# A change to a kernel

A Trainium2 kernel in Tile. Each change is traced through the code before it is run; then its result is given, and at the end why.

## The inputs

The reference program's inputs, by name, type and shape:

~~~text
x: float32 [64, 32, 256]
itok_B_1_198: int32 [64]
itok_B_0_7: int32 [64]
itok_B_0_6: int32 [64]
itok_B_0_15: int32 [64]
L0_cond_weights: float32 [200, 32, 32]
L0_attn_Wq: float32 [2048, 256]
L0_attn_Wk: float32 [2048, 256]
L0_attn_Wv: float32 [2048, 256]
L0_attn_Wg: float32 [2048, 256]
L0_attn_Wo: float32 [256, 2048]
L0_attn_Ws1: float32 [16, 256]
L0_attn_Ws2: float32 [1024, 16]
L0_attn_bs2: float32 [1024]
L0_attn_g_norm_weight: float32 [128]
L0_cond2_Wg: float32 [256, 1024]
L0_cond2_Wu: float32 [256, 1024]
L0_cond2_Wd: float32 [1024, 256]
L0_cond2_Ag: float32 [8, 256, 16]
L0_cond2_Bg: float32 [8, 16, 1024]
L0_cond2_Au: float32 [8, 256, 16]
L0_cond2_Bu: float32 [8, 16, 1024]
L0_cond2_Ad: float32 [8, 1024, 16]
L0_cond2_Bd: float32 [8, 16, 256]
L0_ffn_w1: float32 [682, 256]
L0_ffn_w3: float32 [682, 256]
L0_ffn_w2: float32 [256, 682]
L1_cond_W: float32 [256, 256]
L1_cond_A: float32 [8, 16, 256]
L1_cond_Bm: float32 [8, 256, 16]
L1_cond_scalings: float32 [8]
L1_attn_W_qkv: float32 [256, 768]
L1_attn_b_qkv: float32 [768]
L1_attn_W_dense: float32 [256, 256]
L1_attn_b_dense: float32 [256]
L1_cond2_W: float32 [16, 256, 256]
L1_cond2_b: float32 [16, 256]
L1_ffn_w_gate_up: float32 [1408, 256]
L1_ffn_w_down: float32 [256, 704]
~~~

## The kernel

This version passes the check below. Parts that the changes do not touch are left out, as marked.

~~~python
from contextlib import ExitStack
import numpy as np
import concourse.bass as bass
import concourse.tile as tile
from concourse import mybir
from concourse._compat import with_exitstack
F32 = mybir.dt.float32
I32 = mybir.dt.int32
AF = mybir.ActivationFunctionType
ALU = mybir.AluOpType
AX = mybir.AxisListType
P = 128
B = 64
T = 32
D = 256
NG = 16
ROUND = 12582912.0
_CONST = {}
_NCONST = 0
for _name, _n in (
    ("ident", 128), ("pair", 64), ("cos", 32), ("sin", 32), ("cos4", 4),
    ("sin4", 4), ("causal", 32), ("blk4", 4), ("blk8", 8), ("quad", 4), ("own8", 8), ("odd", 2), ("p_mod32", 1), ("p", 1), ("p_mod16", 1),
# ... lines 23 to 26 left out
_IDX = {"cond_tok": (0, 16), "lora": (16, 80), "lora2": (80, 144), "expert": (144, 208), "expert_tok": (208, 224)}
_NIDX = 224
# ... lines 29 to 32 left out
    def put(name, a):
        lo, hi = _CONST[name]
        c[:, lo:hi] = np.asarray(a, f).reshape(P, hi - lo)
    same = p[:, None] // T == p[None, :] // T
# ... lines 37 to 73 left out
):
    nc = tc.nc
    MULT, ADD, SUB, MAX, MIN = ALU.mult, ALU.add, ALU.subtract, ALU.max, ALU.min
    ctx.enter_context(tc.manual_schedule())
    keep = ctx.enter_context(tc.tile_pool(name="keep", bufs=1))
    psum = ctx.enter_context(tc.tile_pool(name="psum", bufs=8, space=bass.MemoryType.PSUM))
    def bank():
        return psum.tile([P, 512], F32, tag="ps", name="ps")
    ct = keep.tile([P, _NCONST], F32, tag="ct", name="ct")
    it = keep.tile([P, _NIDX], I32, tag="it", name="it")
    nc.sync.dma_start(out=it[:, :16], in_=idxs[:, :16])
    nc.scalar.dma_start(out=ct, in_=consts)
    def const(name):
        lo, hi = _CONST[name]
        return ct[:, lo:hi]
    ident = const("ident")
    xq = [keep.tile([P, 2, D], F32, tag=f"x{q}", name=f"x{q}") for q in range(8)]
    def load_x(first, last):
        for q in range(first, last):
            nc.sync.dma_start(
                out=xq[q], in_=x_in[q * 256 : (q + 1) * 256, :].rearrange("(g p) f -> p g f", p=P)
            )
    load_x(0, 2)
    xg = [xq[g // 2][:, g % 2, :] for g in range(NG)]
    itf = keep.tile([P, _NIDX], F32, tag="itf", name="itf")
    def idx(name, of=itf):
        lo, hi = _IDX[name]
        return of[:, lo:hi]
    cidx = keep.tile([P, NG], I32, tag="cidx", name="cidx")
    nc.vector.tensor_copy(idx("cond_tok"), idx("cond_tok", it))
    nc.vector.tensor_scalar(cidx, idx("cond_tok"), 32.0, const("p_mod32"), MULT, ADD)
    scal = keep.tile([P, 1], F32, tag="scal", name="scal")
    gnwt = keep.tile([P, 1], F32, tag="gnwt", name="gnwt")
    ones = keep.tile([P, P], F32, tag="ones", name="ones")
    mhalf = keep.tile([P, 8], F32, tag="mhalf", name="mhalf")
    eidx = keep.tile([P, B], I32, tag="eidx", name="eidx")
    aidx = keep.tile([P, B], I32, tag="aidx", name="aidx")
    bidx = keep.tile([P, 32], I32, tag="bidx", name="bidx")
    bidf = keep.tile([P, 32], F32, tag="bidf", name="bidf")
    didx = keep.tile([P, 8], I32, tag="didx", name="didx")
    didf = keep.tile([P, 8], F32, tag="didf", name="didf")
    lidx = keep.tile([P, 8], I32, tag="lidx", name="lidx")
    lidf = keep.tile([P, 8], F32, tag="lidf", name="lidf")
    fold = keep.tile([P, P], F32, tag="fold", name="fold")
    def small_tables():
# ... lines 119 to 127 left out
        of_pair = keep.tile([P, 32, 2], F32, tag="m6", name="of_pair")
# ... lines 129 to 134 left out
        own = keep.tile([P, 8, 8], F32, tag="m6", name="own")
# ... lines 136 to 142 left out
        of_chunk = keep.tile([P, 8, 8], F32, tag="m6", name="of_chunk")
# ... lines 144 to 149 left out
    slots = ctx.enter_context(tc.tile_pool(name="slots", bufs=10))
    def slot(name, shape):
        return slots.tile(shape, F32, tag="slot", name=name)
    kept = ctx.enter_context(tc.tile_pool(name="kept", bufs=1))
    f1 = kept.tile([P, 2, 768], F32, tag="f1", name="f1")
    f3 = kept.tile([P, 2, 768], F32, tag="f3", name="f3")
    f2w = kept.tile([P, 6, D], F32, tag="f2w", name="f2w")
    f13 = kept.tile([P, 2, P], F32, tag="f13", name="f13")
    guT = kept.tile([P, 2, 1408], F32, tag="guT", name="guT")
    dnT = kept.tile([P, 6, D], F32, tag="dnT", name="dnT")
    def largest(s, r, v):
        nc.vector.tensor_reduce(s, v, AX.X, MAX, apply_absolute_value=True)
        nc.vector.tensor_scalar(s, s, 1.0 / 127.0, 1e-8, MULT, MAX)
        nc.vector.reciprocal(r, s)
    def rounded(v, s, r):
        nc.vector.tensor_scalar(v, v, r, ROUND, MULT, ADD)
        nc.vector.tensor_scalar(v, v, ROUND, 127.0, SUB, MIN)
        nc.vector.tensor_scalar(v, v, -127.0, s, MAX, MULT)
    def prepare(pool):
        for t, src in ((f1, f1T), (f3, f3T), (f2w, f2T)):
            nc.scalar.dma_start(out=t, in_=src.rearrange("(c p) f -> p c f", p=P))
        nc.gpsimd.memset(dnT[:64, 5, :], 0.0)
        rows = [(wgu[k * P : (k + 1) * P, :], D) for k in range(11)]
        rows += [(wdown[k * P : (k + 1) * P, :], 704) for k in range(2)]
        tiles = {}
        def load_row(k):
            if k < len(rows):
                src, n = rows[k]
                t = pool.tile([P, n], F32, tag=f"row{n}", name=f"row{n}", bufs=2 if n == D else 1)
                nc.scalar.dma_start(out=t, in_=src)
                tiles[k] = t
        for t in (f1, f3, f2w):
            flat = t.rearrange("p c f -> p (c f)")
            part = pool.tile([P, 1], F32, tag="part", name="part")
# ... lines 184 to 188 left out
            s = pool.tile([P, 1], F32, tag="tsc", name="tsc")
            nc.vector.tensor_scalar(s, ps[:, :1], 1.0 / (682 * 256), None, MULT)
            r = pool.tile([P, 1], F32, tag="trc", name="trc")
# ... lines 192 to 203 left out
        for k, (_, n) in enumerate(rows):
            t = tiles.pop(k)
            s = pool.tile([P, 1], F32, tag="qs", name="qs")
            r = pool.tile([P, 1], F32, tag="qr", name="qr")
# ... lines 208 to 228 left out
            if k != 10:
                load_row(k + 2 if k < 10 else k + 1)
    def load(to, src):
        nc.sync.dma_start(out=to, in_=src)
        return to
    mlp = {}
    def load_mlp(part):
        if part == 0:
            for i in range(2):
                mlp["ag", i] = slot(f"ag{i}", [P, 1024])
            mlp["la"] = mlp["ag", 0][:, 768:].rearrange("p (j c i) -> p j c i", j=4, c=2)
            mlp["lbt"] = mlp["ag", 1][:, 768:]
        names = {0: (("cgt", 0), ("cut", 0), ("bx", 0)), 1: (("bx", 1), ("cgt", 1)), 2: (("cut", 1), ("cdt", 0))}
        for key in names.get(part, (("cdt", 1),)):
            name, i = key
            if name == "bx":
                mlp[key] = slot(f"bx{i}", [P, 1024])
                continue
            if name == "cdt":
                mlp[key] = load(
                    slot(f"cdt{i}", [P, 4, D]), cd[i * 512 : (i + 1) * 512, :].rearrange("(c p) f -> p c f", p=P)
                )
            else:
                src = cg if name == "cgt" else cu
                mlp[key] = load(
                    slot(f"{name}{i}", [P, 2, 512]),
                    src[:, i * 512 : (i + 1) * 512].rearrange("(p c) f -> p c f", c=2),
                )
    dram = ctx.enter_context(tc.tile_pool(name="dram", bufs=1, space=bass.MemoryType.DRAM))
    alora = dram.tile([8 * P, 192], F32, tag="alora", name="alora")
    blora = dram.tile([4 * P, 4 * P], F32, tag="blora", name="blora")
    alin = dram.tile([8 * P, 32], F32, tag="alin", name="alin")
    blin = dram.tile([P, D], F32, tag="blin", name="blin")
    own_in = dram.tile([8 * P, D], F32, tag="own_in", name="own_in")
    own_out = dram.tile([8 * P, D], F32, tag="own_out", name="own_out")
    def staged():
        return first.tile([P, D], F32, tag="sg", name="staged", bufs=2)
# ... lines 266 to 283 left out
    def tabulate():
        def ways_in(table, src, lo, rows):
            to = table.rearrange("(a p) v -> p a v", p=P)
            with nc.allow_non_contiguous_dma(reason="ranks of an adapter"):
                nc.sync.dma_start(
                    out=to[:, :, lo : lo + 16], in_=src[rows, :].rearrange("p (a i) -> p a i", i=16)
                )
        def every_other(k):
            return slice(k, D, 2)
# ... lines 293 to 299 left out
        yield
        for i, src in enumerate((ag, au)):
            for k in range(2):
                ways_in(alora, src, k * 32 + i * 16, every_other(k))
            yield
        for k in range(8):
            ways_in(alora, ad, 64 + k * 16, slice(k * P, (k + 1) * P))
            if k % 2:
                yield
        for half in range(2):
            for i, src in enumerate((bg, bu)):
                rows = slice((2 * half + i) * P, (2 * half + i + 1) * P)
                nc.sync.dma_start(
                    out=blora[rows, :].rearrange("p (k f) -> p k f", k=4),
                    in_=src.rearrange("p (k half f) -> p half k f", k=4, half=2)[:, half, :, :],
                )
                yield
    first = ctx.enter_context(tc.tile_pool(name="first", bufs=1))
    chunks = [{} for _ in range(8)]
    def two(ap):
        return ap.rearrange("p (g f) -> p g f", g=2)
    def turned(of, name, pool, bufs=None, groups=(0, 1), to=None):
        ps = bank()
        for gi in groups:
            for c in range(2):
                nc.tensor.transpose(
                    ps[:, c * 256 + gi * P : c * 256 + (gi + 1) * P], of(gi, c), ident
                )
        t = pool.tile([P, 2, 256], F32, tag=name, name=name, bufs=bufs) if to is None else to
        cols = slice(groups[0] * P, (groups[-1] + 1) * P)
        nc.scalar.copy(t[:, :, cols], ps.rearrange("p (c t) -> p c t", c=2)[:, :, cols])
        return t
    def of_batch(m, ch):
        return m[:, ch * 8 : ch * 8 + 8].unsqueeze(2).to_broadcast([P, 8, T])
    def by_batch(ap):
        return ap.rearrange("p (b t) -> p b t", t=T)
    def tokens_in(ch):
        c = chunks[ch]
        third = ch % 3 == 2
        c["xT"] = turned(
            lambda gi, k: xq[ch][:, gi, :].rearrange("p (i two) -> p two i", two=2)[:, k, :],
            "xT3" if third else "xT", w if third else first, 1 if third else 2,
        )
    def tokens_back(ch):
        ps = bank()
        for gi in range(2):
            for k in range(2):
                nc.tensor.transpose(
                    ps[:, gi * 256 + k * P : gi * 256 + (k + 1) * P],
                    chunks[ch]["xT"][:, k, gi * P : (gi + 1) * P], ident,
                )
        nc.scalar.copy(
            xq[ch].rearrange("p g (i two) -> p g two i", two=2), ps.rearrange("p (g two i) -> p g two i", g=2, two=2)
        )
    def gather(to, table, at, held):
        if held:
            row = first.tile([P, 1], I32, tag="at", name="at", bufs=16)
            nc.vector.tensor_copy(row, at)
            at = row
        nc.gpsimd.indirect_dma_start(
            out=to, out_offset=None, in_=table, in_offset=bass.IndirectOffsetOnAxis(ap=at, axis=0)
        )
    def way_in(b):
        return mlp["ag", b // 4][:, b % 4 * 192 : (b % 4 + 1) * 192]
    def fetch_in(ch, b, held=True):
        gather(way_in(b), alora, aidx[:, ch * 8 + b : ch * 8 + b + 1], held)
    def way_out(j):
        return mlp["bx", j // 2][:, j % 2 * 512 : (j % 2 + 1) * 512]
    def fetch_out(ch, j, held=True):
        gather(way_out(j), blora, bidx[:, ch * 4 + j : ch * 4 + j + 1], held)
    def fetch_down(ch, held=True):
        gather(bdt, bd, didx[:, ch : ch + 1], held)
    def fetch_linear(ch):
        rows = slice(ch * P, (ch + 1) * P)
        load(mlp["la"].rearrange("p j c i -> p (j c i)"), own_in[rows, :])
        load(mlp["lbt"], own_out[rows, :])
    def adapters_in(ch):
# ... lines 377 to 387 left out
        c["u1"] = u1 = first.tile([P, 2, 4, T], F32, tag="sg", name="u1", bufs=2)
# ... lines 389 to 392 left out
    def adapters_spread(ch):
# ... lines 394 to 398 left out
        u = first.tile([P, 2, 256], F32, tag="u", name="u")
# ... lines 400 to 404 left out
        c["hT"] = first.tile([P, 8, 256], F32, tag="hT", name="hT")
    def gate_up(ch, k):
        c = chunks[ch]
        part = slice(k % 4 * P, (k % 4 + 1) * P)
        ps = bank()
        c["gu", k] = ps
        for i, name in enumerate(("cgt", "cut")):
            for j in range(2):
                nc.tensor.matmul(
                    ps[:, i * 256 : (i + 1) * 256], lhsT=mlp[name, k // 4][:, j, part],
                    rhs=c["xT"][:, j, :], start=(i == 0 and j == 0), stop=False,
                )
    def gate_up_adapters(ch, g):
# ... lines 418 to 429 left out
        for b, ps in enumerate(banks):
            sg = first.tile([P, 256], F32, tag="sg", name="sg", bufs=2)
            nc.scalar.activation(sg, ps[:, :256], AF.Silu)
            nc.vector.tensor_tensor(c["hT"][:, 4 * g + b, :], ps[:, 256:], sg, MULT)
    def pair_down(ch):
        for gi in range(2):
            nc.scalar.copy(
                adp[:, :, :, gi, :],
                mlp["ag", gi][:, :768].rearrange("p (r v) -> p r v", r=4)[:, :, 64:].rearrange(
                    "p r (k i) -> p r k i", k=8
                ),
            )
# ... lines 442 to 456 left out
    def down(ch):
# ... lines 458 to 470 left out
        yT = big.tile([P, 2, 256], F32, tag="yT", name="yT")
        nc.scalar.copy(yT.rearrange("p c t -> p (c t)"), ps)
        c["yT"] = yT
        c["gT"] = first.tile([P, 8, 256], F32, tag="hT", name="gT")
        nc.vector.memset(c["gT"][64:, 5, :], 0.0)
    def ffn_up(ch, k):
# ... lines 477 to 479 left out
        sg = first.tile([P, 256], F32, tag="sg", name="sg", bufs=2)
# ... lines 481 to 496 left out
    def ffn_down(ch):
        c = chunks[ch]
        ps = bank()
        for k in range(6):
            for i in range(2):
                nc.tensor.matmul(
                    ps[:, i * 256 : (i + 1) * 256], lhsT=f2w[:, k, i::2], rhs=c["gT"][:, k, :],
                    start=(k == 0 and i == 0), stop=(k == 5 and i == 1),
                )
        x = c["xT"].rearrange("p c t -> p (c t)")
        nc.vector.tensor_tensor(x, ps, x, ADD)
    def linear_adapters(ch):
# ... lines 509 to 511 left out
            for j in range(4):
                nc.tensor.matmul(
                    ps[32 * j : 32 * j + 32, :64], lhsT=mlp["la"][:, j, k, :],
                    rhs=c["xT"][:, k, j * 64 : (j + 1) * 64], start=(k == 0), stop=(k == 1),
                )
        xa = big.tile([P, 2, 2, T], F32, tag="xa", name="xa")
        nc.vector.tensor_tensor(
            xa, ps[:, :64].rearrange("p (b t) -> p b t", b=2).unsqueeze(1).to_broadcast([P, 2, 2, T]),
            const("quad").rearrange("p (a b) -> p a b", a=2).unsqueeze(3).to_broadcast([P, 2, 2, T]), MULT,
        )
        c["xa"] = xa
    def linear(ch):
        c = chunks[ch]
        banks = [bank(), bank()]
        for gi in range(2):
            for i in range(2):
                for k in range(2):
                    nc.tensor.matmul(
                        banks[gi][:, i * P : (i + 1) * P], lhsT=lw[:, k, i * P : (i + 1) * P],
                        rhs=c["xT"][:, k, gi * P : (gi + 1) * P], start=(i == 0 and k == 0), stop=False,
                    )
        for i in range(2):
            for gi in range(2):
                rows = slice(64 * gi, 64 * gi + 64)
                nc.tensor.matmul(
                    banks[gi][:, i * P : (i + 1) * P], lhsT=mlp["lbt"][rows, i * P : (i + 1) * P],
                    rhs=c["xa"][rows, :, :, :].rearrange("p a b t -> p (a b t)"), start=False, stop=(i == 1),
                )
        eT = big.tile([P, 2, 256], F32, tag="eT", name="eT", bufs=2)
        for gi in range(2):
            nc.scalar.copy(
                eT[:, :, gi * P : (gi + 1) * P], banks[gi][:, :256].rearrange("p (c t) -> p c t", c=2)
            )
        c["eT"] = eT
    with ExitStack() as s1:
        p1 = s1.enter_context(tc.tile_pool(name="p1", bufs=1))
        work = s1.enter_context(tc.tile_pool(name="work", bufs=2))
        preparing = prepare(s1.enter_context(tc.tile_pool(name="rows", bufs=2)))
        weights = {}
        def load_weights(hq, names=("wq", "wk", "wv", "wg", "wo")):
            got = weights.setdefault(hq, [])
            for name, src in (("wq", wqT), ("wk", wkT), ("wv", wvT), ("wg", wgT)):
                if name not in names:
                    continue
                t = slot(name, [P, 2, 512])
                cols = slice(hq * 512, (hq + 1) * 512)
                if name in ("wv", "wg"):
                    nc.sync.dma_start(out=t, in_=src[:, cols].rearrange("(c p) f -> p c f", p=P))
                else:
                    for c in range(2):
                        halves = src[c * P : (c + 1) * P, cols].rearrange(
                            "p (h half r) -> p half h r", h=4, half=2
                        )
                        for half in range(2):
                            nc.sync.dma_start(
                                out=t[:, c, half * 256 : (half + 1) * 256].rearrange(
                                    "p (h r) -> p h r", h=4
                                ),
                                in_=halves[:, half, :, :],
                            )
                got.append(t)
            if "wo" in names:
                t = slot("wo", [P, 4, D])
                nc.sync.dma_start(
                    out=t, in_=woT[hq * 512 : (hq + 1) * 512, :].rearrange("(h p) m -> p h m", p=P)
                )
                got.append(t)
        def scale_wo(hq):
            t = weights[hq][4]
            nc.vector.tensor_scalar(t, t, gnwt, None, MULT)
        ws1c = p1.tile([P, 2, 16], F32, tag="ws1c", name="ws1c")
        nc.scalar.dma_start(out=ws1c, in_=ws1T.rearrange("(c p) r -> p c r", p=P))
        for name, src, queue in (("wq", wqT, nc.sync), ("wk", wkT, nc.scalar)):
            t, to = slot(f"{name}p", [P, 2, 512]), slot(name, [P, 2, 512])
            queue.dma_start(out=t, in_=src[:, :512].rearrange("(c p) f -> p c f", p=P))
            weights.setdefault(0, []).append(to)
            for c in range(2):
                nc.scalar.copy(
                    to[:, c, :].rearrange("p (half h r) -> p half h r", half=2, h=4),
                    t[:, c, :].rearrange("p (h half r) -> p half h r", h=4, half=2),
                )
        ws2 = p1.tile([P, 1024], F32, tag="ws2", name="ws2")
        for i in range(4):
            nc.sync.dma_start(out=ws2[32 * i : 32 * i + 17, :], in_=ws2T)
        load_x(2, 6)
        load_weights(0, ("wv", "wg"))
        load_x(6, 8)
        nc.sync.dma_start(out=it[:, 16:], in_=idxs[:, 16:])
        nc.sync.dma_start(out=gnwt, in_=gnw)
        load_weights(0, ("wo",))
        nc.sync.dma_start(out=scal, in_=lscal)
        load_weights(1)
        ws1 = p1.tile([P, 2, 4, 32], F32, tag="ws1", name="ws1")
        nc.vector.memset(ws1, 0.0)
        cwt = p1.tile([P, NG, T], F32, tag="cwt", name="cwt")
        def gather_cond(q):
            for g in range(q * 4, q * 4 + 4):
                nc.gpsimd.indirect_dma_start(
                    out=cwt[:, g, :], out_offset=None, in_=condw,
                    in_offset=bass.IndirectOffsetOnAxis(ap=cidx[:, g : g + 1], axis=0),
                )
        hsT = [p1.tile([P, 2, 512], F32, tag=f"hsT{q}", name=f"hsT{q}") for q in range(4)]
        own = first.tile([P, NG, 4, T], F32, tag="hT", name="own")
        def own_weights(lo, hi):
            shape = [P, hi - lo, 4, T]
            nc.vector.tensor_tensor(
                own[:, lo:hi, :, :], cwt[:, lo:hi, :].unsqueeze(2).to_broadcast(shape),
                const("blk4").unsqueeze(1).unsqueeze(3).to_broadcast(shape), MULT,
            )
        def condition(q, halves=(0, 1)):
            banks = [bank(), bank()]
            for gi in range(halves[0] * 2, halves[-1] * 2 + 2):
                g = q * 4 + gi
                for c in range(2):
                    nc.tensor.matmul(
                        banks[c][:, gi * P : (gi + 1) * P],
                        lhsT=xg[g][:, c * P : (c + 1) * P],
                        rhs=own[:, g, :, :].rearrange("p a b -> p (a b)"),
                        start=True, stop=True,
                    )
            cols = slice(halves[0] * 256, halves[-1] * 256 + 256)
            for c in range(2):
                nc.scalar.copy(hsT[q][:, c, cols], banks[c][:, cols])
        rT = [p1.tile([P, 512], F32, tag=f"rT{q}", name=f"rT{q}") for q in range(4)]
        def low_rank(q, halves=(0, 1)):
            cols = slice(halves[0] * 256, halves[-1] * 256 + 256)
            ps = bank()
            for c in range(2):
                nc.tensor.matmul(
                    ps[:, cols], lhsT=ws1[:, c, :, :].rearrange("p i r -> p (i r)"), rhs=hsT[q][:, c, cols],
                    start=(c == 0), stop=(c == 1),
                )
            nc.scalar.activation(rT[q][:, cols], ps[:, cols], AF.Identity, bias=const("row16"))
        for q in range(4):
            gather_cond(q)
        nc.gpsimd.memset(mhalf, -0.5)
        nc.gpsimd.memset(ones, 1.0)
        for i in range(4):
            nc.vector.tensor_copy(ws1[:, :, i, :16], ws1c)
        own_weights(0, 1)
        own_weights(1, 2)
        condition(0, (0,))
        low_rank(0, (0,))
        own_weights(2, 4)
        cosb = const("cos").unsqueeze(1).to_broadcast([P, 16, T])
        sinb = const("sin").unsqueeze(1).to_broadcast([P, 16, T])
        steps = [(hq, q) for hq in range(4) for q in range(8)]
        state = [{} for _ in steps]
        def at(i):
            hq, q = steps[i]
            return hq, q, weights[hq], hsT[q // 2], (q % 2) * 256, state[i]
        def project_qk(i, which, pr):
            hq, q, w, hs, lo, s = at(i)
            wt = w[0 if which == "q" else 1]
            ps = bank()
            for half in range(2):
                for c in range(2):
                    nc.tensor.matmul(
                        ps[:, half * 256 : (half + 1) * 256],
                        lhsT=wt[:, c, half * 256 + pr * P : half * 256 + (pr + 1) * P],
                        rhs=hs[:, c, lo : lo + 256], start=(c == 0), stop=(c == 1),
                    )
            a = work.tile([P, 2, 256], F32, tag="ra", name="ra")
            b = work.tile([P, 2, 256], F32, tag="rb", name="rb")
            def by_t(ap):
                return ap.rearrange("p (b t) -> p b t", t=T)
            nc.vector.tensor_tensor(by_t(a.rearrange("p h t -> p (h t)")), by_t(ps), cosb, MULT)
            nc.vector.tensor_tensor(by_t(b.rearrange("p h t -> p (h t)")), by_t(ps), sinb, MULT)
            t = work.tile([P, 2, 256], F32, tag=f"{which}T", name=f"{which}T", bufs=2)
            nc.gpsimd.tensor_tensor(t[:, 0, :], a[:, 0, :], b[:, 1, :], SUB)
            nc.gpsimd.tensor_tensor(t[:, 1, :], a[:, 1, :], b[:, 0, :], ADD)
            s[which, pr] = t
        def by_parity(ap):
            return ap.rearrange("p (r e d) -> p r e d", r=2, e=2)
        def project_v(i):
            hq, q, w, hs, lo, s = at(i)
            for gi in range(2):
                ps = bank()
                for c in range(2):
                    nc.tensor.matmul(
                        ps, lhsT=hs[:, c, lo + gi * P : lo + (gi + 1) * P], rhs=w[2][:, c, :],
                        start=(c == 0), stop=(c == 1),
                    )
                t = work.tile([P, 512], F32, tag="v", name="v", bufs=2)
                nc.scalar.copy(t, ps)
                s["v", gi] = t
        def project_g(i):
            hq, q, w, hs, lo, s = at(i)
            g = work.tile([P, 4, 256], F32, tag="g", name="g", bufs=1)
            for pr in range(2):
                ps = bank()
                for e in range(2):
                    h = pr * 2 + e
                    for c in range(2):
                        nc.tensor.matmul(
                            ps[:, e * 256 : (e + 1) * 256], lhsT=w[3][:, c, h * P : (h + 1) * P],
                            rhs=hs[:, c, lo : lo + 256], start=(c == 0), stop=(c == 1),
                        )
                nc.scalar.activation(
                    g[:, pr * 2 : pr * 2 + 2, :].rearrange("p e t -> p (e t)"), ps, AF.Silu
                )
            s["g"] = g
        E32 = float(np.exp(np.float32(32.0)))
        def slots_exp(i):
            hq, q, w, hs, lo, s = at(i)
            r = rT[q // 2]
            es = work.tile([P, 4, 256], F32, tag="es", name="es")
            banks = [bank() for _ in range(4)]
            for j in range(4):
                rows = slice(32 * j, 32 * j + 17)
                if j < 2:
                    l, m = r[rows, lo + j * P : lo + (j + 1) * P], ws2[rows, hq * 256 : (hq + 1) * 256]
                else:
                    c0 = hq * 256 + (j - 2) * P
                    l, m = ws2[rows, c0 : c0 + P], r[rows, lo : lo + 256]
                nc.tensor.matmul(banks[j][:, :256], lhsT=l, rhs=m, start=True, stop=True)
# ... lines 728 to 730 left out
        def slots_clip(i):
            flat = state[i]["es"].rearrange("p k m -> p (k m)")
            nc.vector.tensor_scalar(flat, flat, E32, 1.0 / E32, MIN, MAX)
        def quarters(product):
            for e in range(2):
                for at in range(2):
                    out = at ^ e
                    product(e, slice(64 * at, 64 * at + 64), slice(64 * out, 64 * out + 64))
        def cumsum(i):
# ... lines 740 to 742 left out
                def product(e, rows, out):
                    nc.tensor.matmul(
                        banks[e][out, gi * P : (gi + 1) * P].rearrange("p (r m) -> p r m", r=2),
                        lhsT=const("pair")[rows, :],
                        rhs=by_parity(s["es"][:, gi, :])[rows, :, e, :], start=True, stop=True,
                    )
                quarters(product)
            t = work.tile([P, 2, 256], F32, tag="enz", name="enz")
# ... lines 751 to 753 left out
        def scores(i):
            s = state[i]
            banks = [bank(), bank()]
            for gi in range(2):
                for pr in range(2):
                    k = gi * 2 + pr
                    for half in range(2):
                        for e in range(2):
                            r = slice(64 * e, 64 * e + 64)
                            for bp in range(2):
                                tok = slice(gi * P + bp * 64, gi * P + bp * 64 + 64)
                                nc.tensor.matmul(
                                    banks[e][64 * bp : 64 * bp + 64, k * 64 : (k + 1) * 64],
                                    lhsT=s["k", pr][r, half, tok], rhs=s["q", pr][r, half, tok],
                                    start=(half == 0), stop=(half == 1),
                                )
            aT = work.tile([P, 2, 4, 64], F32, tag="aT", name="aT", bufs=1)
# ... lines 771 to 776 left out
        def attend(i):
# ... lines 778 to 781 left out
                def product(e, rows, out):
                    h = pr * 2 + e
                    nc.tensor.matmul(
                        banks[e][out, k * 64 : (k + 1) * 64], lhsT=s["aT"][rows, e, k, :],
                        rhs=s["es"][rows, gi, h * 64 : (h + 1) * 64], start=True, stop=True,
                    )
                quarters(product)
            ok = work.tile([P, 8, 64], F32, tag="ok", name="ok", bufs=1)
# ... lines 790 to 794 left out
            nmx = work.tile([P, 8], F32, tag="nmx", name="nmx")
            nc.vector.tensor_reduce(nmx, ok, AX.X, MAX, negate=True)
            qv = work.tile([P, 8, 64], F32, tag="qv", name="qv", bufs=1)
            rs = work.tile([P, 8], F32, tag="rs", name="rs")
# ... lines 799 to 804 left out
        def weigh(i):
            s = state[i]
            qe = work.tile([P, 512], F32, tag="qe", name="qe", bufs=1)
# ... lines 808 to 812 left out
            e2 = work.tile([P, 2, 2, 2], F32, tag="e2", name="e2")
            rs = s["rs"].rearrange("p (e g r) -> p e g r", e=2, g=2)
            nc.scalar.activation(e2[:, :, :, 0], rs[:, 0], AF.Square, scale=1e-5**0.5)
            for half in range(2):
                here, there = slice(half * 64, half * 64 + 64), slice(64 - half * 64, P - half * 64)
                nc.scalar.activation(e2[here, :, :, 1], rs[there, 1], AF.Square, scale=1e-5**0.5)
            e2 = e2.rearrange("p g r e -> p (g r e)")
            s["qe"], s["e2"] = qe, e2
        def turn_qe(i):
            s = state[i]
            ps = bank()
            for k in range(4):
                nc.tensor.transpose(
                    ps[:, k * P : (k + 1) * P], s["qe"][:, k * P : (k + 1) * P], ident
                )
            t = work.tile([P, 4, P], F32, tag="qeT", name="qeT", bufs=1)
            nc.scalar.copy(t.rearrange("p k t -> p (k t)"), ps)
            s["qeT"] = t
        def mix(i):
# ... lines 832 to 845 left out
            w2T = work.tile([P, 2, 4, 64], F32, tag="w2T", name="w2T", bufs=1)
# ... lines 847 to 852 left out
        def values(i):
# ... lines 854 to 856 left out
            for gi in range(2):
                for h in range(4):
                    for half in range(2):
                        rows = slice(64 * half, 64 * half + 64)
                        k = gi * 4 + h
                        for d in range(2):
                            nc.tensor.matmul(
                                po[half][d * 64 : (d + 1) * 64, k * 64 : (k + 1) * 64],
                                lhsT=s["v", gi][rows, h * P + d * 64 : h * P + (d + 1) * 64],
                                rhs=s["w2T"][rows, h % 2, gi * 2 + h // 2, :], start=True, stop=True,
                            )
            sq = work.tile([P, 8, 2, 64], F32, tag="sq", name="sq", bufs=1)
            for half in range(2):
                nc.scalar.activation(
                    sq[:, :, half, :], po[half].rearrange("p (k t) -> p k t", k=8), AF.Square
                )
            s["sq"] = sq
        def norm(i):
# ... lines 875 to 884 left out
            f = work.tile([P, 8], F32, tag="f", name="f")
            nc.vector.scalar_tensor_tensor(f, sums.rearrange("p (k t) -> p k t", k=8)[:, :, 0], 1.0 / P, s["e2"], MULT, ADD)
            f2 = work.tile([P, 8], F32, tag="f2", name="f2")
            nc.gpsimd.tensor_tensor(f2, f, mhalf, ALU.pow)
            s["f2"] = f2
        def gate(i):
            s = state[i]
            og = work.tile([P, 4, 256], F32, tag="og", name="og", bufs=1)
            to = og.rearrange("p h (g a t) -> p a g h t", g=2, a=2)
            by = s["g"].rearrange("p h (g a t) -> p a g h t", g=2, a=2)
            for half in range(2):
                nc.vector.tensor_tensor(
                    to[:, half], s["po"][half].rearrange("p (g h t) -> p g h t", g=2, h=4), by[:, half], MULT
                )
            s["og"] = og
# ... lines 900 to 917 left out
        def turn(n):
            def on(i, f, *a):
                if 0 <= i < len(steps):
                    f(i, *a)
            def more(*at):
                if n in at:
                    next(beyond)
            def ahead():
                if 2 <= n < len(steps):
                    next(preparing, None)
            N = len(steps)
# ... lines 929 to 943 left out
            on(n - 1, values)
            on(n, attend)
            on(n + 1, cumsum)
            more(N)
            if n >= 5:
                next(owning, None)
            on(n, weigh)
            on(n + 1, project_qk, "q", 1)
            on(n + 1, project_qk, "k", 1)
            on(n - 1, gate)
            on(n, project_v)
            on(n, project_g)
            if n == -1:
                low_rank(0, (1,))
                own_weights(8, 16)
            if n < 2:
                low_rank(n + 2)
            if n == 1:
                small_tables()
                next(preparing)
            ahead()
            more(N - 1)
            on(n, turn_qe)
            ahead()
            on(n - 1, norm)
            more(N)
        def chunk_0():
            tokens_in(0)
            yield
            adapters_in(0)
            yield
            adapters_spread(0)
            for k in range(4):
                gate_up(0, k)
            yield
            gate_up_adapters(0, 0)
            yield
            for k in range(4, 8):
                gate_up(0, k)
            yield
            gate_up_adapters(0, 1)
            yield
        beyond = chunk_0()
        tabulating, owning = tabulate(), own_tables()
        for n in range(-1, len(steps) + 2):
            turn(n)
            if n in (25, 30, 31, 33):
                load_mlp((25, 30, 31, 33).index(n))
            if 26 <= n < 30:
                fetch_in(0, 2 * (n - 26), False)
                fetch_in(0, 2 * (n - 26) + 1, False)
            if 28 <= n < 30:
                fetch_out(0, n - 28, False)
            if n == 30:
                for j in range(2, 4):
                    fetch_out(0, j, False)
            if n >= 3:
                next(tabulating, None)
            if n in (8, 16):
                load_weights(n // 8 + 1)
            if n % 8 == 0 and n < 32:
                scale_wo(n // 8)
        for _ in preparing:
            pass
    w = ctx.enter_context(tc.tile_pool(name="w", bufs=1))
    big = ctx.enter_context(tc.tile_pool(name="big", bufs=1))
    work = ctx.enter_context(tc.tile_pool(name="work2", bufs=2))
    def load_w(name, shape, src):
        return load(w.tile(shape, F32, tag=name, name=name), src)
    bdt = w.tile([P, D], F32, tag="bdt", name="bdt")
    fetch_down(0, False)
    adp = w.tile([P, 4, 8, 2, 16], F32, tag="adp", name="adp")
    fetch_linear(0)
    ud = w.tile([P, 2, 4, T], F32, tag="ud", name="ud")
    lw = load_w("lw", [P, 2, D], lwT.rearrange("(p c) f -> p c f", c=2))
    wqk = w.tile([P, 2, 4, 2, 2, 32], F32, tag="wqk", name="wqk")
    bqk = w.tile([P, 2, 2, 32], F32, tag="bqk", name="bqk")
    with nc.allow_non_contiguous_dma(reason="sixteen columns of a head"):
        for o in range(2):
            for which in range(2):
                for h in range(2):
                    for c in range(2):
                        (nc.sync, nc.scalar)[c].dma_start(
                            out=wqk[:, c, :, o, which, h * 16 : (h + 1) * 16],
                            in_=wqkv[c * P : (c + 1) * P, :].rearrange(
                                "p (o i h s d) -> p o s h i d", o=2, i=4, h=2, s=3
                            )[:, o, which, h, :, :],
                        )
        for i in range(4):
            for o in range(2):
                for which in range(2):
                    load(
                        bqk[32 * i : 32 * i + 32, o, which, :].rearrange("p (h d) -> p h d", h=2),
                        bqkv.rearrange("(o i h s d) -> o i s h d", o=2, i=4, h=2, s=3)[
                            o, i, which, :, :
                        ].partition_broadcast(32),
                    )
        wv = w.tile([P, 2, 16, 16], F32, tag="wv2", name="wv2")
        for c in range(2):
            load(wv[:, c, :, :], wqkv[c * P : (c + 1) * P, :].rearrange("p (h s d) -> p s h d", s=3, d=16)[:, 2, :, :])
        bv = load_w("bv", [P, 16, 16], bqkv.rearrange("(h s d) -> s h d", s=3, d=16)[2, :, :].partition_broadcast(P))
    dw = load_w("dw", [P, 2, D], wdense.rearrange("(c p) f -> p c f", p=P))
    db = load_w("db", [P, 2], bdense.rearrange("(p two) -> p two", two=2))
    vt = w.tile([P, 2, 16, 16], F32, tag="vt", name="vt")
    def queries_keys(ch):
        c = chunks[ch]
        qk = work.tile([P, 2, 4, 128], F32, tag="qk", name="qk", bufs=1)
        for gi in range(2):
            ps = bank()
            for b in range(4):
                for k in range(2):
                    for i in range(4):
                        nc.tensor.matmul(
                            ps[32 * i : 32 * i + 32, b * P : (b + 1) * P],
                            lhsT=c["eT"][:, k, gi * P + b * T : gi * P + (b + 1) * T],
                            rhs=wqk[:, k, i, :, :, :].rearrange("p o s d -> p (o s d)"),
                            start=(k == 0), stop=(k == 1),
                        )
            nc.vector.tensor_tensor(
                qk[:, gi, :, :], ps.rearrange("p (b f) -> p b f", b=4),
                bqk.rearrange("p o s d -> p (o s d)").unsqueeze(1).to_broadcast([P, 4, P]), ADD,
            )
        ra = work.tile([P, 64, 4], F32, tag="ra4", name="ra4", bufs=1)
        rb = work.tile([P, 64, 4], F32, tag="rb4", name="rb4", bufs=1)
        flat = qk.rearrange("p g b f -> p (g b f)")
        v = flat.rearrange("p (x d) -> p x d", d=16)
        def freq(name, lo, n):
            return const(name)[:, lo : lo + n].unsqueeze(1).to_broadcast([P, 64, n])
        nc.vector.tensor_tensor(ra, v[:, :, 0:4], freq("cos4", 0, 4), MULT)
        nc.vector.tensor_tensor(rb[:, :, 0:2], v[:, :, 2:4], freq("sin4", 0, 2), MULT)
        nc.vector.tensor_tensor(rb[:, :, 2:4], v[:, :, 0:2], freq("sin4", 2, 2), MULT)
        nc.vector.tensor_tensor(v[:, :, 0:4], ra, rb, ADD)
        qkT = work.tile([P, 16, 2, T], F32, tag="qkT", name="qkT", bufs=1)
        nc.vector.transpose(qkT.rearrange("p k s t -> p (k s t)"), flat)
        kb = work.tile([P, 16, 2, T], F32, tag="kb", name="kb", bufs=1)
        nc.scalar.activation(kb[:, :, 0, :], qkT[:, :, 1, :], AF.Copy, scale=const("head2")[:, 0:1])
        nc.vector.tensor_scalar(kb[:, :, 1, :], qkT[:, :, 1, :], const("head2")[:, 1:2], None, MULT)
        c["qkT"], c["kb"] = qkT, kb
    def project_values(ch):
        c = chunks[ch]
        ps = bank()
        for gi in range(2):
            for k in range(2):
                nc.tensor.matmul(
                    ps[:, gi * 256 : (gi + 1) * 256], lhsT=c["eT"][:, k, gi * P : (gi + 1) * P],
# ... lines 1089 to 1094 left out
    def attn_scores(ch, k):
# ... lines 1096 to 1110 left out
        s = work.tile([P, 2, 16, T], F32, tag="sc", name="sc", bufs=1)
# ... lines 1112 to 1118 left out
        mx = work.tile([P, 32], F32, tag="mx2", name="mx2")
# ... lines 1120 to 1122 left out
    def attn_exp(ch):
        c = chunks[ch]
        flat = c["s"].rearrange("p h j -> p (h j)")
        nc.scalar.activation(flat, flat, AF.Exp, scale=0.25)
    def attn_weights(ch):
        c = chunks[ch]
        rs = work.tile([P, 32], F32, tag="rs2", name="rs2")
        nc.vector.tensor_reduce(rs, c["s"], AX.X, ADD)
        nc.vector.reciprocal(rs, rs)
        nc.vector.tensor_tensor(c["s"], c["s"], rs.unsqueeze(2).to_broadcast([P, 32, T]), MULT)
        pT = work.tile([P, 32, T], F32, tag="pT", name="pT", bufs=1)
        nc.vector.transpose(pT.rearrange("p h t -> p (h t)"), c["s"].rearrange("p h j -> p (h j)"))
        c["pT"] = pT
    def attn_values(ch, heads=4):
        c = chunks[ch]
        banks = [bank() for _ in range(4)]
        tiles = 8 // heads
        for gi in range(2):
            for o in range(2):
                for i in range(tiles):
                    h = o * 8 + i * heads
                    to, n = slice(i * P // tiles, (i + 1) * P // tiles), heads * T
                    for b in range(4):
                        r = slice(32 * b, 32 * b + 32)
                        k = gi * 2 + o
                        nc.tensor.matmul(
                            banks[b][to, k * n : (k + 1) * n],
                            lhsT=vt[r, gi, h : h + heads, :].rearrange("p h d -> p (h d)"),
                            rhs=c["pT"][r, gi * 16 + h : gi * 16 + h + heads, :].rearrange("p h t -> p (h t)"),
                            start=True, stop=True,
                        )
        aoT = work.tile([P, 4, 4, T], F32, tag="aoT", name="aoT", bufs=1)
# ... lines 1155 to 1177 left out
    def fetch(ch, b, held=True):
        got = experts.setdefault(ch, {})
        if b < 8:
            at, table = eidx[:, ch * 8 + b : ch * 8 + b + 1], ew
            t = work.tile([P, 2, D], F32, tag="we", name="we", bufs=8)
            to = t.rearrange("p c f -> p (c f)")
            got[b] = t
        else:
            at, table = idx("expert_tok", it)[:, ch * 2 + b - 8 : ch * 2 + b - 7], eb
            if b == 8:
                got[8] = work.tile([P, 2, D], F32, tag="eb", name="eb", bufs=1)
            to = got[8][:, b - 8, :]
        gather(to, table, at, held)
    def run_experts(ch, groups=(0, 1)):
        c = chunks[ch]
# ... lines 1193 to 1203 left out
        if groups[0] == 0:
            c["y"] = work.tile([P, 2, D], F32, tag="y", name="y", bufs=1)
            c["y3T"] = work.tile([P, 2, 256], F32, tag="y3T", name="y3T", bufs=1)
# ... lines 1207 to 1210 left out
        s = work.tile([P, 2], F32, tag="ys", name="ys")
        r = work.tile([P, 2], F32, tag="yr", name="yr")
# ... lines 1213 to 1215 left out
    def turn_y(ch, groups=(0, 1)):
        c = chunks[ch]
        turned(lambda gi, k: c["y"][:, gi, k * P : (k + 1) * P], "", None, None, groups, c["y3T"])
    def quant_up(ch, gi):
        c = chunks[ch]
        h = work.tile([P, 704], F32, tag="h", name="h")
        for n in range(2):
            pair = []
            for lo in (n * 352, 704 + n * 352):
                ps = bank()
                for k in range(2):
# ... lines 1227 to 1229 left out
                    )
                pair.append(ps)
            sg = work.tile([P, 352], F32, tag="sg2", name="sg2")
            nc.scalar.activation(sg, pair[0][:, :352], AF.Silu)
            nc.vector.tensor_tensor(h[:, n * 352 : (n + 1) * 352], pair[1][:, :352], sg, MULT)
        c["h", gi] = h
    def quant_h(ch, gi):
        h = chunks[ch]["h", gi]
        s = work.tile([P, 1], F32, tag="hs", name="hs")
        r = work.tile([P, 1], F32, tag="hr", name="hr")
        largest(s, r, h)
        rounded(h, s, r)
    def turn_h(ch, gi):
        c = chunks[ch]
        if gi == 0:
            c["h3T"] = work.tile([P, 2, 6, P], F32, tag="h3T", name="h3T", bufs=1)
        h, h3T = c["h", gi], c["h3T"]
        ps, last = bank(), bank()
        for k in range(4):
            nc.tensor.transpose(ps[:, k * P : (k + 1) * P], h[:, k * P : (k + 1) * P], ident)
        for k, lo in ((0, 512), (1, 576)):
            nc.tensor.transpose(last[:, k * P : (k + 1) * P], h[:, lo : lo + P], ident)
        nc.scalar.copy(h3T[:, gi, 0:4, :], ps.rearrange("p (k t) -> p k t", k=4))
        nc.scalar.copy(h3T[:, gi, 4:6, :], last[:, :256].rearrange("p (k t) -> p k t", k=2))
    def quant_down(ch, gi):
        c = chunks[ch]
        apart = ch >= 5
        if gi == 0:
            c["res"] = work.tile([P, 2, D], F32, tag="res", name="res", bufs=1)
        if gi == 0 or apart:
            c["last"] = bank()
        ps, res = c["last"], c["res"]
        for k in range(6):
            nc.tensor.matmul(
                ps[:, gi * D : (gi + 1) * D], lhsT=c["h3T"][:, gi, k, :], rhs=dnT[:, k, :],
                start=(k == 0), stop=(k == 5),
            )
        if apart:
            nc.vector.tensor_tensor(res[:, gi, :], ps[:, gi * D : (gi + 1) * D], xq[ch][:, gi, :], ADD)
            nc.sync.dma_start(out=out[ch * 256 + gi * P : ch * 256 + (gi + 1) * P, :], in_=res[:, gi, :])
        elif gi == 1:
            nc.vector.tensor_tensor(res, two(ps), xq[ch], ADD)
            nc.sync.dma_start(
                out=out[ch * 256 : (ch + 1) * 256, :].rearrange("(g p) f -> p g f", p=P), in_=res
            )
    def turn2(n):
        def on(i, f, *a):
            if 0 <= i < 8:
                f(i, *a)
        last = n == 7
        begun = n == 0
        def gu(*ks):
            for k in ks:
                if not begun:
                    on(n, gate_up, k)
        if not begun:
            on(n, adapters_in)
        on(n - 1, queries_keys)
        if not begun:
            on(n, adapters_spread)
        if n > 1:
            on(n - 1, project_values)
        for k in range(8):
            gu(k)
            if k == 3:
                if not begun:
                    on(n, gate_up_adapters, 0)
                on(n - 2, run_experts)
                for i in range(4):
                    on(n - 1, attn_scores, i)
            elif k == 5:
                on(n - 1, attn_exp)
                on(n, pair_down)
                for b in range(4):
                    on(n - 1, fetch, b)
                for b in range(8 if begun else 3):
                    on(n + 1, fetch_in, b)
            elif k == 6:
                on(n - 2, turn_y)
        if not begun:
            on(n, gate_up_adapters, 1)
        on(n - 1, attn_weights)
        if n == 1:
            project_values(0)
            tokens_in(2)
        on(n - 2, quant_up, 0)
        on(n - 2, quant_h, 0)
        on(n, down_adapters)
        if not begun:
            for b in range(3, 8):
                on(n + 1, fetch_in, b)
        if not last:
            on(n - 2, quant_up, 1)
            on(n - 2, quant_h, 1)
        on(n, down)
        on(n - 2, tokens_back)
        if n != 1:
            on(n + 1, tokens_in)
        if not last:
            on(n - 2, turn_h, 0)
            on(n - 2, turn_h, 1)
        on(n - 1, attn_values)
        for b in range(4, 8):
            on(n - 1, fetch, b)
        on(n, ffn_up, 0)
        for j in range(2):
            on(n + 1, fetch_out, j)
        on(n, ffn_up, 1)
        for j in range(2, 4):
            on(n + 1, fetch_out, j)
        on(n, ffn_up, 2)
        on(n - 1, fetch, 8)
        on(n - 1, fetch, 9)
        on(n, ffn_up, 3)
        on(n + 1, fetch_down)
        on(n, ffn_up, 4)
        if last:
            on(n - 1, attn_out)
        on(n, ffn_up, 5)
        if last:
            on(n - 2, quant_up, 1)
            on(n - 2, quant_h, 1)
            on(n - 1, run_experts)
            for b in range(4):
                fetch(7, b, False)
        else:
            on(n - 2, quant_down, 0)
        on(n, ffn_down)
        if last:
            on(n - 2, turn_h, 0)
            on(n - 2, turn_h, 1)
        else:
            on(n - 2, quant_down, 1)
            on(n - 1, attn_out)
        on(n, linear_adapters)
        on(n, linear)
        on(n + 1, fetch_linear)
    def drain():
        turn_y(6)
        queries_keys(7)
        for b in (4, 5, 8):
            fetch(7, b)
        quant_up(6, 0)
        for k in range(4):
            attn_scores(7, k)
# ... lines 1375 to 1407 left out
def kernel(**inputs):
# ... lines 1409 to 1411 left out
    def per_token(i):
        return np.repeat(i.reshape(NG, 4).T, T, axis=0)
    def to_all(i):
        return np.broadcast_to(i[None, :], (P, i.shape[0]))
# ... lines 1416 to 1422 left out
    def ranks(m):
        return m.transpose(1, 0, 2).reshape(m.shape[1], -1)
    def padded(m, axis):
        pad = [(0, 0), (0, 0)]
        pad[axis] = (0, 768 - m.shape[axis])
        return np.pad(m, pad)
# ... lines 1429 to 1468 left out
    for name, v in arrays.items():
        v = np.ascontiguousarray(v)
        sent[f"in_{name}"] = v
        args.append(
            nc.dram_tensor(f"in_{name}", v.shape, mybir.dt.from_np(v.dtype), kind="ExternalInput").ap()
        )
    args.append(nc.dram_tensor("out_0", (B * T, D), F32, kind="ExternalOutput").ap())
# ... lines 1476 to 1480 left out
~~~

## The check

Each version is built for the chip and then run in the instruction-level simulator with its race detector on. The run must end, and the outputs must be finite and agree with the reference within bounds. A version can fail by a data race, a semaphore race, a deadlock, NaN or inf, wrong values, a read of memory that it has not written, or a refusal by the build. The simulator fills memory that was never written with NaN and refuses most reads of bytes that still belong to an earlier tile. Tile gives a tile its slot at its first write; tiles of one tag take their slots in the order in which the code first writes them, while other ready work may be reordered; a deadlock over slots is found when the kernel is built.

## Change 1, to the kernel above

~~~diff
--- before.py
+++ after.py
@@ -581,15 +581,19 @@
             nc.vector.tensor_scalar(t, t, gnwt, None, MULT)
         ws1c = p1.tile([P, 2, 16], F32, tag="ws1c", name="ws1c")
         nc.scalar.dma_start(out=ws1c, in_=ws1T.rearrange("(c p) r -> p c r", p=P))
+        as_given = []
         for name, src, queue in (("wq", wqT, nc.sync), ("wk", wkT, nc.scalar)):
-            t, to = slot(f"{name}p", [P, 2, 512]), slot(name, [P, 2, 512])
-            queue.dma_start(out=t, in_=src[:, :512].rearrange("(c p) f -> p c f", p=P))
-            weights.setdefault(0, []).append(to)
+            as_given.append(slot(f"{name}p", [P, 2, 512]))
+            queue.dma_start(out=as_given[-1], in_=src[:, :512].rearrange("(c p) f -> p c f", p=P))
+        def in_order(which):
+            to = slot("w" + "qk"[which], [P, 2, 512])
+            weights.setdefault(0, []).insert(which, to)
             for c in range(2):
                 nc.scalar.copy(
                     to[:, c, :].rearrange("p (half h r) -> p half h r", half=2, h=4),
-                    t[:, c, :].rearrange("p (h half r) -> p half h r", h=4, half=2),
-                )
+                    as_given[which][:, c, :].rearrange("p (h half r) -> p half h r", h=4, half=2),
+                )
+        in_order(0)
         ws2 = p1.tile([P, 1024], F32, tag="ws2", name="ws2")
         for i in range(4):
             nc.sync.dma_start(out=ws2[32 * i : 32 * i + 17, :], in_=ws2T)
@@ -600,7 +604,6 @@
         nc.sync.dma_start(out=gnwt, in_=gnw)
         load_weights(0, ("wo",))
         nc.sync.dma_start(out=scal, in_=lscal)
-        load_weights(1)
         ws1 = p1.tile([P, 2, 4, 32], F32, tag="ws1", name="ws1")
         nc.vector.memset(ws1, 0.0)
         cwt = p1.tile([P, NG, T], F32, tag="cwt", name="cwt")
@@ -652,6 +655,8 @@
         own_weights(1, 2)
         condition(0, (0,))
         low_rank(0, (0,))
+        in_order(1)
+        load_weights(1)
         own_weights(2, 4)
         cosb = const("cos").unsqueeze(1).to_broadcast([P, 16, T])
         sinb = const("sin").unsqueeze(1).to_broadcast([P, 16, T])
@@ -1013,6 +1018,7 @@
     bdt = w.tile([P, D], F32, tag="bdt", name="bdt")
     fetch_down(0, False)
     adp = w.tile([P, 4, 8, 2, 16], F32, tag="adp", name="adp")
+    pair_down(0)
     fetch_linear(0)
     ud = w.tile([P, 2, 4, T], F32, tag="ud", name="ud")
     lw = load_w("lw", [P, 2, D], lwT.rearrange("(p c) f -> p c f", c=2))
@@ -1299,7 +1305,8 @@
                     on(n - 1, attn_scores, i)
             elif k == 5:
                 on(n - 1, attn_exp)
-                on(n, pair_down)
+                if not begun:
+                    on(n, pair_down)
                 for b in range(4):
                     on(n - 1, fetch, b)
                 for b in range(8 if begun else 3):
~~~

### Trace

1. The hunks in order.
 - (a) The staging loop is split. `wqp` and `wkp` are both taken and loaded first. A new `in_order(which)` takes the reordered tile from tag `slot`, inserts it into `weights[0]` and does two ScalarE copies. `in_order(0)` runs at once.
 - (b) `load_weights(1)` is removed after the `lscal` load.
 - (c) `in_order(1)` and `load_weights(1)` are placed after `low_rank(0, (0,))`.
 - (d) `pair_down(0)` is called right after `adp` is made. It reads `ag0` and `ag1` and writes `adp`.
 - (e) In `turn2`, `pair_down` is skipped when `begun`, that is for n = 0.

2. Hunk (a), list order. Does `weights[0]` still read wq, wk, wv, wg, wo?
 - `in_order(0)` inserts at 0, giving [wq].
 - `load_weights(0, ("wv", "wg"))` fetches the same list through `setdefault` and appends, giving [wq, wv, wg].
 - `load_weights(0, ("wo",))` gives [wq, wv, wg, wo].
 - `in_order(1)` does `insert(1, wk)`, giving [wq, wk, wv, wg, wo].
 - Index 4 is first used by `scale_wo(0)` at n = 0, and indices 0 to 3 by `at(i)` within `turn`. Both lie after hunk (c), so no reader meets the short list.

3. Hunk (a), names and data. `"w" + "qk"[which]` gives `wq` and `wk`. `as_given[0]` is loaded on sync from wqT, and `as_given[1]` on the scalar queue from wkT. Each copy reads `as_given[which][:, c, :]` with the view h, half, r and writes half, h, r, which are the former shapes. Two copies with c = 0 and 1 fill all of [P, 2, 512]. Both operands are SBUF fp32 on ScalarE, which is legal. The wkT DMA is issued before the wq copies on ScalarE, so the copy at `in_order(1)` waits only for a transfer already issued.

4. Slots, bufs = 10, counted by first writes.
 - Old order: wqp, wq0, wkp, wk0, wv0, wg0, wo0, wq1, wk1, wv1, then wg1 and wo1 need freed slots.
 - New order: wqp(0), wkp(1), wq0(2), wv0(3), wg0(4), wo0(5), wk0(6), wq1(7), wk1(8), wv1(9), then wg1 and wo1.
 - Can wg1 and wo1 get a place? `wqp` is last read by `in_order(0)` and `wkp` by `in_order(1)`. Both stand before `load_weights(1)` in the code, so two slots become free without help from later work. The tile count is twelve in both versions.
 - Had `load_weights(1)` stayed in its old place, wo1 would have preceded the wk copies. Hunk (b) takes it away and hunk (c) puts it behind them.

5. Does ScalarE wait on something behind the sync queue's wait? The wo1 DMA on sync waits for the `in_order(1)` copies. Those follow `condition(0, (0,))` and `low_rank(0, (0,))` on ScalarE. These need `xq[0]`, `own`, `ws1` and the constants.
 - `xq[0]` comes from `load_x(0, 2)`, early on sync.
 - `own` comes from `cwt`, gathered on GpSimd through `cidx`, made from `it[:, :16]`, the first sync load.
 - `ws1` comes from `ws1c`, loaded on the scalar queue, and VectorE copies.
 - None is issued on sync after `load_weights(1)`. No cycle forms.

6. Later generations: `load_weights(2)` after `turn(8)`. Five tiles need the places of wq0, wk0, wv0, wg0 and wo0.
 - If slots were taken strictly in turn, the new order gives wq2<-wq0, wk2<-wv0, wv2<-wg0, wg2<-wo0, wo2<-wk0. The old one gave wkp, wk0, wv0, wg0, wo0.
 - The question is whether wg2 waiting on wo0 instead of wo2 can hang. The last readers of wo0 are in left-out lines of `turn` or `leave`. In both orders the batch of five includes wo0's place, and the same sync queue stands behind it; wg2 moves that wait one DMA group earlier.
 - hq = 2 is first projected for step 16, at about turn 15, well beyond the last use of a head quarter that ends with step 7. Nothing printed for steps 7 to 10 needs a weight of quarter 2. The suspicion closes on `steps = [(hq, q) ...]`.
 - From the 17th tile on (wq3 taking wq1's place, and so on) the sequence is the same as before, so `load_mlp` at n = 25 meets the same pattern.

7. Hunk (c), first reads. wq1 through wo1 are first read near step 8 and by `scale_wo(1)` at n = 8. wk0 is first read by `project_qk` in `turn(-1)` or later. The writes come earlier in the code and Tile adds the waits. The next ScalarE reader of `hsT` is untouched by the two inserted copies.

8. Hunk (d), who wrote the bytes? `pair_down(0)` reads `mlp["ag", gi][:, :768]`, viewed as r = 4 rows of 192, columns 64 to 191.
 - `fetch_in(0, b)` writes `way_in(b)`, all 192 columns. At n = 26 b = 0, 1; at n = 27 b = 2, 3; at n = 28 b = 4, 5; at n = 29 b = 6, 7. All eight lie before the phase ends.
 - The table `alora` gets columns 64 to 191 from the eight `ways_in(alora, ad, 64 + k * 16, ...)` calls, 16 wide each. `tabulate` starts at n = 3 and makes at most about a dozen printed yields, so it is past them by n = 26; some of its lines are left out. These gathers are not altered.

9. Hunk (d), the destination. `adp` is assigned on the line before, so the closure finds it. Its copy shape is [P, 4, 8, 16] on both sides. The `w` pool lies in space that `p1` gave up, so the first write of `adp` must wait for that pool's last accesses. Could ScalarE be asked to release that space behind this wait? Every use of `p1`, `work` and `rows` is inside `with ExitStack() as s1`, including `for _ in preparing: pass`, hence earlier on ScalarE. No loop of waits arises.

10. Neighbours of `pair_down(0)`. `fetch_linear(0)` writes `la` and `lbt`, which are columns 768 on of `ag0` and `ag1`, apart from columns 0 to 767. The scalar-queue DMAs for `wqk` come after it and need nothing from sync that waits on them.

11. Hunk (e). For n = 0, `pair_down` was at k == 5, just before `fetch_in(1, b)` for all eight b. The copies now come earlier still, so those gathers overwrite `ag` only after the read, with Tile's wait on the same tiles. `down_adapters` for n = 0 runs later in `turn2(0)` and reads `adp`; its body is partly left out. For n = 1 to 7 `begun` is False and `on(n, pair_down)` runs, so each chunk fills `adp` exactly once, before its `down_adapters`.

12. Weighing. No certain fault was found. The riskiest new access is the early `pair_down(0)` into recycled space, closed by the `s1` block ending before `w` opens and by the gathers at n = 26 to 29. The slot order is closed by `in_order(1)` standing before `load_weights(1)`. The unseen last reader of wo0 leaves a small chance of a slot deadlock. The forecast is a pass.

Verdict before the run: it passes the check (chance of passing: 88 in 100).

### Result

The version passed the check. It also gave the right result on a Trainium2 chip.

## Why change 1 passed

A near version deadlocked:

~~~text
DeadlockException: Deadlock detected!
Tile wk_251 (needed by I-252, InstTensorCopy from kernel.py::592) is waiting for a slot of tag 'slot' of pool 'slots' (bufs=10); all of that tag's slots are held by wg_146, wg_167, wk_160, wkp_130, wo_152, wo_169, wq_132, wq_155, wv_144, wv_165.
If the tiles on a line above must be live at the same time, raise bufs= for their tag or give some of them another tag.
  line 1483, in kernel: with tile.TileContext(nc) as tc:
~~~

From that version to this one:

~~~diff
--- before.py
+++ after.py
@@ -605,5 +605,4 @@
         load_weights(0, ("wo",))
         nc.sync.dma_start(out=scal, in_=lscal)
-        load_weights(1)
         ws1 = p1.tile([P, 2, 4, 32], F32, tag="ws1", name="ws1")
         nc.vector.memset(ws1, 0.0)
@@ -658,4 +657,5 @@
         low_rank(0, (0,))
         in_order(1)
+        load_weights(1)
         own_weights(2, 4)
         cosb = const("cos").unsqueeze(1).to_broadcast([P, 16, T])
~~~

The change could most easily break at the tag `slot`, which has bufs=10 and receives twelve tiles before the first projections. Up to `low_rank(0, (0,))`, six are written: `wqp`, `wkp` and the first `wq`, `wv`, `wg`, `wo`. Then `in_order(1)` writes the first `wk`, which takes the seventh slot, and its copies are the last readers of `wkp`. `load_weights(1)` comes after it: three more tiles fill the ten slots, and its `wg` and `wo` take the places of `wqp` and `wkp`, both of which are released by copies earlier in the code.

The near version had `load_weights(1)` first. Its five tiles took the four free slots and the place of `wqp`. The message lists the ten holders: `wkp_130` plus nine weight tiles; `wk_251`, needed by I-252, an `InstTensorCopy`, waits. `wkp_130` is freed only by the copies that write `wk_251`, and the other nine are held for later work of the steps, which stands behind projections that need this `wk`. The rule, stated with the check, is that a tile gets its slot at its first write and tiles of one tag are written in code order. The build found the cycle, so no program resulted. The old kernel copied `wk` in the staging loop, before `load_weights(1)`, and was protected by that.

The trace in hindsight. The forecast was right. Step 4 decided it: it puts `in_order(1)` ahead of `load_weights(1)` and notes that the two staging slots come free by earlier copies. It stopped short of naming the cycle through `wkp`. Step 5 rightly followed the sync wait back to sources issued earlier.

Step 6's list "The old one gave wkp, wk0, wv0, wg0, wo0" follows only from its supposition of slots taken strictly in turn. The message reports a wait because all ten slots are held, so a tile may take any freed slot; read that way, `wkp`'s place had already gone to the second group, so the five places are those of wq0, wk0, wv0, wg0 and wo0, as that step's own first sentence says. Step 6 is false at "From the 17th tile on (wq3 taking wq1's place": twelve tiles and the five of quarter 2 come first, so `wq3` is the 18th tile, and the 17th is `wo2`, which that step's own lists place differently in the two orders. Step 7's "ScalarE reader of `hsT`" matches no printed line: ScalarE writes `hsT`, and the printed readers are matmuls. Step 6 also rested on left-out readers of wo0, and step 8 on left-out lines of `tabulate`. The pass settles both doubts, and step 12's slot doubt, for this build.

To carry over. When a copy that frees a staging tile is delayed, and its output shares the staging tile's tag, count first writes in code order and check that the output gets a slot before later prefetches fill the tag.
